# A change to a kernel

A Trainium2 kernel in raw Bass. Each change is traced through the code before it is run; then its result is given, and at the end why.

## The inputs

From the reference program:

~~~python
kernel_name = 'mk_gnn_ffn_d1_gnn_r8_68f33d'
~~~

The reference program's inputs, by name, type and shape:

~~~text
x: float32 [6250, 256]
src: int32 [106250]
dst: int32 [106250]
edge_weight: float32 [106250]
L0_gnn_W: float32 [256, 256]
L0_gnn_a1: float32 [256, 1]
L0_gnn_a2: float32 [256, 1]
L0_ffn_W_fx: float32 [256, 512]
L0_ffn_b_fx: float32 [512]
L0_ffn_W_x: float32 [256, 512]
L0_ffn_b_x: float32 [512]
L0_ffn_W_slice: float32 [64, 64]
L0_ffn_b_slice: float32 [64]
L0_ffn_W_q: float32 [64, 64]
L0_ffn_W_k: float32 [64, 64]
L0_ffn_W_v: float32 [64, 64]
L0_ffn_W_out: float32 [512, 256]
L0_ffn_b_out: float32 [256]
L0_ffn_temperature: float32 [1, 8, 1, 1]
~~~

## The kernel

This version passes the check below. Parts that the changes do not touch are left out, as marked.

~~~python
import numpy as np
from contextlib import ExitStack
import concourse.bass as bass
from concourse import mybir
F32 = mybir.dt.float32
BF16 = mybir.dt.bfloat16
I32 = mybir.dt.int32
U8 = mybir.dt.uint8
ALU = mybir.AluOpType
ACT = mybir.ActivationFunctionType
AX = mybir.AxisListType
P = 128
N = 6250
F = 256
E = 106250
NB = -(-N // P)
TAIL = N - (NB - 1) * P
ECOL = E // P
EREST = E - ECOL * P
EC = 832
TQ = 19
T = NB * TQ
OV = -(-(E // P + NB) // 2) * 2
PB = TQ * P + P
LL = NB * PB + OV * P + (EC - ECOL) * P
GC = 32
HC = GC // 2
NG = EC // GC
GS = GC + 1
VB = 2 * NB
G0 = 2
assert NG % 2 == 0 and (NG - G0) * 2 == NB - 1
UG = (5, 10, 15, TQ)
BF = 5
AH = 9
H = 8
G = 64
D = 64
HG = H * G
NP2 = H // 2
GW = F + 1
U = 8
Q = 7
assert NB % Q == 0
EPS = 1e-5
SCALE = float(D) ** -0.5
ds = bass.ds
class Chain:
    def __init__(self, eng, sem):
        self.eng, self.sem, self.n, self.loop, self.per = eng, sem, 0, 0, 0
    def __call__(self, ins):
        ins.then_inc(self.sem, 1)
        self.n += 1
        self.eng.wait_ge(self.sem, self.loop + self.n)
        return self
    def enter(self, i, first, per):
        self.loop = (i - first) * per
    def leave(self, count, per):
        self.loop = 0
        self.n += (count - 1) * per
def build(nc, x, src, dst, ew, W, a1, a2, W_fx, b_fx, W_x, b_x, W_slice, b_slice, W_q, W_k, W_v,
          W_out, b_out, temp, out, gtab, srt, ovs):
    with ExitStack() as ctx:
        def sb(name, shape, dt=F32):
            return ctx.enter_context(nc.sbuf_tensor(name, shape, dt))
        def sem(name):
            return ctx.enter_context(nc.semaphore(name))
        bank = [ctx.enter_context(nc.psum_tensor(f"bank{i}", [P, 512], F32)) for i in range(8)]
        res = sb("res", [P, NB, F])
        big = sb("big", [P, 4 * NB * P])
        swt = big[:, :].rearrange("p (c n) -> p c n", c=4)
        accf = big[:, 0:NB * GW]
        srec = sb("srec", [P, 2, T])
        rows_t = sb("rows", [P, TQ * GW])
        rows = rows_t[:, :].rearrange("p (u w) -> p u w", w=GW)
        S_t = sb("S", [P, TQ * P])
        S = S_t[:, :].rearrange("p (u r) -> p u r", r=P)
        class Carve:
            def __init__(self, t, at, end):
                self.t, self.at, self.end = t, at, end
            def __call__(self, n, dt=F32):
                v = self.t[:, self.at:self.at + n]
                self.at += n
                assert self.at <= self.end
                return v if dt == F32 else v.bitcast(dt)
        carve = Carve(big, NB * GW, 4 * NB * P)
        rowi = carve(EC, I32)
        coli = carve(EC, I32)
# ... lines 89 to 97 left out
        zeros = carve(LL // P)
        cnt, ntf, ctf, base = carve(NB), carve(NB), carve(NB), carve(NB)
        nti = carve(NB, I32)
        first = carve(NB)
        limit = carve(NB)
        jump = carve(NB)
        st6 = carve(6 * NB).rearrange("p (b s) -> p b s", s=6)
        mean = carve(NB)
        var, lnv, rstd, nmr, nwt = carve(NB), carve(NB), carve(NB), carve(NB), carve(NB)
        carve = Carve(rows_t, 0, TQ * GW)
        mask = carve(EC // 4, U8)
        onesb = carve(EC // 2, BF16)
        lower = carve(P)
        lowerb = carve(P // 2, BF16)
        iotab = carve(P // 2, BF16)
        iota1 = carve(P)
        carve = Carve(big, 0, NB * GW)
        hot_s = [carve(HC * P).rearrange("p (j s) -> p j s", s=P) for k in range(2)]
        hot_v = [carve(HC * VB).rearrange("p (j v b) -> p j v b", v=2, b=NB) for k in range(2)]
        GSB = -(-NB * GS // 2)
        flags = [carve(GSB, BF16)[:, 0:NB * GS] for k in range(2)]
        flags3 = [t.rearrange("p (b j) -> p b j", j=GS) for t in flags]
        reset = carve(GSB, BF16)[:, 0:NB * GS]
        run = carve(GSB, BF16)[:, 0:NB * GS]
        run3 = run.rearrange("p (b j) -> p b j", j=GS)
        buckets = carve(NB * GC // 2, BF16).rearrange("p (b j) -> p b j", j=GC)
        prod = carve(NB * GC // 2, BF16).rearrange("p (b j) -> p b j", j=GC)
        cntp = [carve(NB, BF16) for k in range(2)]
        runs = [carve(P)[0:VB, :] for k in range(2)]
        firstc = carve(1)
        over = carve(1)
        oneb = carve(1, BF16)[:, 0:1]
        carve = Carve(rows_t, 0, TQ * GW)
        offi = carve(OV, I32)
        iota_t = carve(OV)
        ge = carve(OV)
        orec = carve(2)
        oreci = carve(1, I32)
        oidx = carve(1, I32)
        olo = carve(2, I32)
        olof = carve(1)
        orow = carve(GW)
        oS = carve(P)
        carve = Carve(S_t, 0, TQ * P)
        Wg = carve(2 * GW).rearrange("p (k w) -> p k w", k=2)
        Gt = carve(2 * GW).rearrange("p (k w) -> p k w", k=2)
        a2b = carve(F)
        xn1 = carve(2 * F).rearrange("p (k f) -> p k f", k=2)
        xT1 = carve(2 * F).rearrange("p (k f) -> p k f", k=2)
        carve = Carve(rows_t, 0, TQ * GW)
        Wfx = carve(2 * HG).rearrange("p (k n) -> p k n", k=2)
        Wo = carve(NP2 * F).rearrange("p (c f) -> p c f", f=F)
        Pm = carve(NP2 * F).rearrange("p (c f) -> p c f", f=F)
        bfx = carve(HG)[0:1, :]
        nbT = carve(HG)[0:1, :]
        bob = carve(F)[0:G, :]
        W3 = carve(3 * P).rearrange("p (i n) -> p i n", n=P)
        carve = Carve(S_t, 0, TQ * P)
        stg = carve(2 * HG).rearrange("p (k n) -> p k n", k=2)
        ot = carve(2 * F).rearrange("p (k f) -> p k f", k=2)
        iota = sb("iota", [P, P])
        iotap = sb("iotap", [P, 1])
        ident = sb("ident", [P, P])
        ones = sb("ones", [P, P])
        valid = sb("valid", [P, NB])
        padf = sb("padf", [P, 1])
        a1b = sb("a1b", [P, F])
        Wxs = sb("Wxs", [P, 2, HG])
        bxs = sb("bxs", [1, HG])
        zrow = sb("zrow", [1, P])
        Ws2 = sb("Ws2", [P, P])
        tb = sb("tb", [P, H])
        bsr = sb("bsr", [1, G])
        bxc = sb("bxc", [P, NP2])
        Wxr = srec[:, :, :].rearrange("p t k -> p (t k)")[:, 0:1024].rearrange("p (k m f) -> p k m f", k=2, m=2)
        WxT = rows_t[:, 2048:2048 + 1024].rearrange("p (c f) -> p c f", f=F)
        novi = sb("novi", [1, 1], I32)
        slowi = sb("slowi", [1, 1], I32)
        idx = sb("idx", [VB, 2], I32)
        ctcol = sb("ctcol", [NB, 1])
        part = sb("part", [P, Q])
        sm = sb("sm", [P, 2, 4])
        hm = sb("hm", [P, 3, H])
        RI, ZD, ZA, EX, LG, LD, VA, LV, RS, NW, NM = range(11)
# ... lines 182 to 184 left out
        def col(n):
            return bc[:, n:n + 1]
        ring_s = sb("ring_s", [P, 2, U], I32)
        ring_r = sb("ring_r", [P, 2, U])
# ... lines 189 to 191 left out
        lof = sb("lof", [P, 2, TQ])
        ovr = sb("ovr", [P, 2, GW])
        ag = sb("ag", [P, GW])
        xn = sb("xn", [P, F])
        xT = sb("xT", [P, F])
# ... lines 197 to 200 left out
        def pairs(t, n=P):
            return t.rearrange("p (c n) -> p c n", n=n)
        MnT = S_t[:, 0:2 * HG].rearrange("p (k n) -> p k n", k=2)
        Mn = S_t[:, 2 * HG:4 * HG].rearrange("p (c f) -> p c f", f=F)
        tokc = pairs(S_t[:, 4 * HG:4 * HG + F], G)
        srf = srec[:, :, :].rearrange("p k t -> p (k t)")
        tokd = pairs(srf[:, 0:HG])
# ... lines 208 to 229 left out
        s_stage = sem("s_stage")
        s_scat = [sem(f"s_scat{k}") for k in range(2)]
        s_pack = sem("s_pack")
        s_flag = sem("s_flag")
        s_base = sem("s_base")
        s_bs = sem("s_bs")
        s_cp = sem("s_cp")
        s_tot = sem("s_tot")
        s_idx0 = sem("s_idx0")
        s_hs = sem("s_hs")
        s_hv = sem("s_hv")
        s_put = sem("s_put")
        s_out = sem("s_out")
        s_run = sem("s_run")
        s_long = sem("s_long")
        s_longt = sem("s_longt")
        s_slow = sem("s_slow")
        s_gen = sem("s_gen")
        s_srec0 = sem("s_srec0")
# ... lines 249 to 276 left out
        s_gx = sem("s_gx")
        s_gt = sem("s_gt")
        s_gd = [sem(f"s_gd{k}") for k in range(2)]
# ... lines 280 to 299 left out
        s_M = sem("s_M")
# ... lines 301 to 322 left out
        LAST = NB - 1
        block = ctx.enter_context(nc.Block())
        @block.sync
        def _(sp):
# ... lines 327 to 336 left out
            for d, s in wloads:
                sp.dma_start(d, s).then_inc(s_w, 16)
            sp.dma_start(res[:, 0:LAST, :], x[0:LAST * P, :].rearrange("(b p) f -> p b f", p=P)).then_inc(s_x, 16)
            sp.dma_start(res[0:TAIL, LAST, :], x[LAST * P:N, :]).then_inc(s_x, 16)
            def store_g(b, k):
                sp.wait_ge(s_gt, b + 1)
                sp.dma_start(gtab[ds(b * P, P), :], Gt[:, k, :]).then_inc(s_gd[k], 16)
            with sp.Fori(0, NB // 2) as i:
                for k in range(2):
# ... lines 346 to 348 left out
            slow = sp.to_reg(sp.value_load(slowi[0:1, 0:1], min_val=0, max_val=1))
            sp.wait_ge(s_run, 16 * NG)
            with sp.If_ne(slow, 0):
                for k in range(2):
# ... lines 353 to 355 left out
            def lists(lo, hi, sem):
                for k in range(2):
                    sp.dma_start(srec[:, k, lo * TQ:hi * TQ].rearrange("p (b t) -> p b t", t=TQ),
                                 srt[k * LL + lo * PB:k * LL + hi * PB, :].rearrange("(b q) o -> b (q o)", q=PB)[:, 0:TQ * P]
                                 .rearrange("b (p t) -> p b t", t=TQ)).then_inc(sem, 16)
# ... lines 361 to 373 left out
            def load_ov(b, k, start=False):
                if not start:
                    sp.wait_ge(s_ev, b - 1)
                sp.dma_start(ovr[:, k, :], ovs[:, ds(b, 1), :].rearrange("p o w -> p (o w)")).then_inc(s_ov[k], 16)
# ... lines 378 to 391 left out
            def store_o(b, k, n=P):
                sp.wait_ge(s_os, b + 1)
                sp.dma_start(out[ds(b * P, n), :], ot[0:n, k, :]).then_inc(s_od[k], 16)
# ... lines 395 to 401 left out
        def _(pool):
# ... lines 403 to 413 left out
            def values(g, k):
                pool.wait_ge(s_flag, g + 1)
                for h in range(2):
                    if not (isinstance(g, int) and g == 0):
                        pool.wait_ge(s_put, g * 2 + h - 1)
                    for i, t in enumerate((packf, ewf)):
                        m = pool.tensor_tensor(hot_v[h][:, :, i, :],
                                               flags3[k][:, :, 1 + h * HC:1 + (h + 1) * HC].rearrange("p b j -> p j b"),
                                               t[:, ds(g * GC + h * HC, HC)].unsqueeze(2).broadcast_to([P, HC, NB]), ALU.mult)
                    m.then_inc(s_hv, 1)
            def send(g, k):
                if isinstance(g, int) and g == 0:
                    pool.wait_ge(s_zdma, 32)
                else:
                    pool.wait_ge(s_run, g * 16)
                pool.wait_ge(s_idx0, g + 1)
                pool.wait_ge(s_out, g + 1)
                pool.sem_inc(s_tick, 1)
                pool.indirect_dma_start(
                    srt[:, :], bass.IndirectOffsetOnAxis(ap=idx[:, k:k + 1], axis=0), runs[k], None).then_inc(s_run, 16)
# ... lines 434 to 460 left out
            with pool.If_ne(slow, 0):
# ... lines 462 to 465 left out
                with pool.Fori(1, EC // (2 * U)) as i:
                    for k in range(2):
                        scatter(i, k)
            pool.wait_ge(s_gd[0], 16 * (NB // 2 + 1))
            pool.wait_ge(s_gd[1], 16 * (NB // 2))
            with pool.If_ne(slow, 0):
                pool.wait_ge(s_nov, 1)
# ... lines 473 to 482 left out
            def gather(b, k, start=False):
                pool.wait_ge(s_idx, b + 1)
                for lo, hi in zip((0,) + UG, UG):
                    if not start:
                        pool.wait_ge(s_seg, b * TQ - TQ + hi)
                        pool.sem_inc(s_tick, 1)
                    for u in range(lo, hi):
                        pool.indirect_dma_start(
                            rows[:, u, :], None, gtab[:, :],
                            bass.IndirectOffsetOnAxis(ap=ring_i[:, k, u:u + 1], axis=0)).then_inc(s_row[u], 16)
            gather(0, 0, True)
            gather(1, 1)
            with pool.Fori(1, NB // 2) as i:
                for k in range(2):
                    gather(i * 2 + k, k)
            gather(LAST, 0)
        @block.vector
        def _(dve):
            step = Chain(dve, s_dve)
            v = nc.vector
            v.memset(rowi[:, ECOL:EC], NB * P)
            v.memset(coli[:, ECOL:EC], 0)
            v.memset(ewf[:, ECOL:EC], 0.0).then_inc(s_clear, 1)
            v.memset(zeros, 0.0).then_inc(s_clear, 1)
            v.memset(res[:, LAST, :], 0.0).then_inc(s_clear, 1)
            v.memset(Ws2[:, :], 0.0).then_inc(s_zero, 1)
            v.memset(zrow[:, :], 0.0).then_inc(s_zs, 1)
            v.memset(reset, 1.0)
            step(v.memset(oneb, 1.0))
            v.memset(reset.rearrange("p (b j) -> p b j", j=GS)[:, :, 0:1], 0.0)
            dve.wait_ge(s_const, 7)
            v.tensor_scalar(ident[:, :], iota[:, :], iotap[:, 0:1], None, ALU.is_equal)
            v.tensor_scalar(lower, iota[:, :], iotap[:, 0:1], None, ALU.is_gt)
            v.tensor_scalar(lowerb, iota[:, :], iotap[:, 0:1], None, ALU.is_gt)
            step(v.tensor_copy(iotab, iota[:, :]))
# ... lines 518 to 523 left out
            step(v.tensor_scalar(padf[:, :], iotap[:, :], float(TAIL), None, ALU.is_ge))
            step(v.tensor_scalar(valid[:, LAST:NB], padf[:, :], -1.0, 1.0, ALU.mult, ALU.add))
            dve.wait_ge(s_edge, 96)
            step(v.tensor_scalar(sloti, rowi, 7, None, ALU.logical_shift_right))
            step(v.tensor_scalar(tmpi, rowi, P - 1, None, ALU.bitwise_and))
            step(v.tensor_copy(hif, sloti))
            step(v.tensor_copy(hib, sloti))
            step(v.scalar_tensor_tensor(tmpi, coli, 7, tmpi, ALU.logical_shift_left, ALU.bitwise_or))
            v.tensor_copy(packf, tmpi).then_inc(s_pack, 1)
            def flag(g, k):
                if not (isinstance(g, int) and g < 2):
                    dve.wait_ge(s_hv, g * 2 - 2)
                v.tensor_tensor(flags3[k][:, :, 1:GS],
                                hib[:, ds(g * GC, GC)].unsqueeze(1).broadcast_to([P, NB, GC]),
                                buckets, ALU.is_equal).then_inc(s_flag, 1)
            def rank(g, k):
                start = isinstance(g, int) and g == 0
                dve.wait_ge(s_bs, g + 1)
                step(v.tensor_tensor_scan(run, reset, flags[k], 0.0, ALU.mult, ALU.add))
                if not (isinstance(g, int) and g < 2):
                    dve.wait_ge(s_tot, g - 1)
                v.tensor_tensor(cntp[k][:, :].rearrange("p (v b) -> p v b", v=2),
                                run3[:, :, GC:GS].rearrange("p b o -> p o b").broadcast_to([P, 2, NB]),
                                flags3[k][:, :, 0:1].rearrange("p b o -> p o b").broadcast_to([P, 2, NB]),
                                ALU.subtract).then_inc(s_cp, 1)
                step(v.tensor_tensor(prod, run3[:, :, 1:GS], flags3[k][:, :, 1:GS], ALU.mult))
                step(v.tensor_reduce(rankf[:, ds(g * GC, GC)], prod.rearrange("p b j -> p j b"), AX.X, ALU.add))
                for h in range(2):
                    if not start:
                        dve.wait_ge(s_put, g * 2 + h - 1)
                    v.tensor_tensor(hot_s[h],
                                    rankf[:, ds(g * GC + h * HC, HC)].unsqueeze(2).broadcast_to([P, HC, P]),
                                    iota1.unsqueeze(1).broadcast_to([P, HC, P]), ALU.is_equal).then_inc(s_hs, 1)
            def place(g, k, last=False):
                dve.wait_ge(s_tot, g + 1)
                if last:
                    return
                if not (isinstance(g, int) and g == 0):
                    dve.wait_ge(s_run, g * 16)
                v.tensor_scalar(idx[:, 1 - k:2 - k], bank[2][0:VB, 0:1], float(TQ * P), firstc[0:VB, :],
                                ALU.min, ALU.add).then_inc(s_idx0, 1)
            flag(0, 0)
            flag(1, 1)
            rank(0, 0)
            place(0, 0)
            flag(2, 0)
            rank(1, 1)
            place(1, 1)
            dve.wait_ge(s_w, 16 * len(wloads))
            for k in range(2):
                step(v.tensor_tensor_reduce(xn1[:, k, :], Wg[:, k, 0:F], a2b, 1.0, 0.0, ALU.mult, ALU.add,
                                            accum_out=Wg[:, k, F:GW]))
            step(v.tensor_scalar(tb[:, :], tb[:, :], 0.1, 5.0, ALU.max, ALU.min))
            step(v.reciprocal(tb[:, :], tb[:, :]))
            dve.wait_ge(s_wxs, 1)
            tbc = tb[:, :].unsqueeze(2)
            for k in range(2):
# ... lines 581 to 589 left out
            def stats(b, view):
                return v.bn_stats(st6[:, ds(b, 1), :].rearrange("p o s -> p (o s)"), view)
            def norm_stats():
                v.tensor_tensor(mean[:, :], st6[:, :, 1], st6[:, :, 4], ALU.add)
# ... lines 594 to 607 left out
                for q in range(Q):
                    stats(i * Q + q, res[:, ds(i * Q + q, 1), :].rearrange("p o f -> p (o f)"))
            step(v.tensor_copy(part[:, 0:1], iota[:, 0:1]))
            norm_stats()
            def gate(b, k, first):
                dve.wait_ge(s_gx, b + 1)
                step(v.tensor_scalar(sm[:, k, 1:2], sm[:, k, 0:1], 1.0, None, ALU.add))
                if not first:
                    dve.wait_ge(s_gd[k], (b - k) * 8)
                step(v.reciprocal(Gt[:, k, F:GW], sm[:, k, 1:2]))
                v.tensor_scalar(Gt[:, k, 0:F], bank[3 + k][:, 0:F], Gt[:, k, F:GW], None,
                                ALU.mult).then_inc(s_gt, 1)
            def both(g, k, i, last=False):
                if not last:
                    flag(g + 1, 1 - k)
                rank(g, k)
                place(g, k, last)
                if i is not None:
                    for j in range(2):
                        gate(i * 2 - 2 + j, j, isinstance(i, int) and i == 1)
            both(G0, 0, None)
            both(G0 + 1, 1, 1)
            n0 = step.n
            with dve.Fori(1, (NG - G0) // 2 - 1) as i:
                step.enter(i, 1, 2 * (2 * 2 + 3))
                for k in range(2):
                    both(i * 2 + (G0 + k), k, i * 2 + k)
            assert step.n - n0 == 2 * (2 * 2 + 3)
            step.leave((NG - G0) // 2 - 2, 2 * (2 * 2 + 3))
            both(NG - 2, 0, NG - 2 - G0)
            both(NG - 1, 1, NG - 1 - G0, True)
            step(v.tensor_reduce(part[:, 0:1], rankf, AX.X, ALU.max))
            step(v.tensor_scalar(part[:, 1:2], part[:, 0:1], float(P), None, ALU.is_gt))
            step(v.tensor_scalar(part[0:VB, 2:3], bank[2][0:VB, 0:1], float(TQ * P), None, ALU.is_gt))
            v.tensor_tensor(part[0:VB, 1:2], part[0:VB, 1:2], part[0:VB, 2:3], ALU.max).then_inc(s_long, 1)
            dve.wait_ge(s_longt, 1)
            step(v.tensor_reduce(part[0:1, 3:4], bank[0][0:1, 0:P], AX.X, ALU.max))
            v.tensor_copy(slowi[:, :], part[0:1, 3:4]).then_inc(s_slow, 1)
            dve.wait_ge(s_slow, 1)
            slow = dve.to_reg(dve.value_load(slowi[0:1, 0:1], min_val=0, max_val=1))
            for j in range(2):
                gate(NB - 3 + j, j, False)
            gate(LAST, 0, False)
            with dve.If_ne(slow, 0):
                gstep = Chain(dve, s_gen)
                dve.wait_ge(s_run, 16 * NG)
                v.memset(accf, 0.0)
                gstep(v.memset(slotf[:, 0:ECOL], 0.0))
                with dve.Fori(0, NB // Q) as i:
                    gstep.enter(i, 0, Q + 1)
                    for q in range(Q):
                        gstep(v.tensor_scalar(scan, hif, iota[:, ds(i * Q + q, 1)], 0.0, ALU.is_equal, ALU.add,
                                              accum_out=part[:, q:q + 1]))
                    gstep(v.tensor_copy(cnt[:, ds(i * Q, Q)], part[:, :]))
                gstep.leave(NB // Q, Q + 1)
                dve.sem_inc(s_cnt, 1)
                gstep(v.tensor_scalar(first[:, :], iota[:, 0:NB], float(PB), None, ALU.mult))
                gstep(v.tensor_scalar(limit[:, :], first[:, :], float(TQ * P), None, ALU.add))
                dve.wait_ge(s_pre, 1)
                gstep(v.tensor_scalar(ntf[:, :], bank[0][:, 64:64 + NB], float(-TQ * P), 0.0, ALU.add, ALU.max))
                gstep(v.tensor_scalar(nti[:, :], ntf[:, :], float(P - 1), None, ALU.add))
                gstep(v.tensor_scalar(nti[:, :], nti[:, :], 7, None, ALU.logical_shift_right))
# ... lines 670 to 675 left out
                gstep(v.tensor_scalar(base[:, :], base[:, :], -1.0, None, ALU.add))
                v.tensor_scalar(novi[:, :], ctf[0:1, NB - 1:NB], 1.0, None, ALU.max).then_inc(s_nov, 1)
                dve.wait_ge(s_nov, 1)
                with dve.Fori(0, NB) as b:
                    gstep.enter(b, 0, 6)
                    gstep(v.tensor_scalar(mask[:, :], hif, iota[:, ds(b, 1)], None, ALU.is_equal))
                    gstep(v.tensor_tensor_scan(scan, onesb[:, :], mask[:, :], base[:, ds(b, 1)], ALU.mult, ALU.add))
# ... lines 683 to 689 left out
            with dve.If_ne(slow, 0):
# ... lines 691 to 708 left out
                with dve.Fori(0, nov) as t:
# ... lines 710 to 719 left out
                    dve.wait_ge(s_oseg, t + 1)
                    v.tensor_tensor(accf[:, ds(off, GW)], accf[:, ds(off, GW)], bank[0][:, 0:GW], ALU.add).then_inc(s_oadd, 1)
                    dve.wait_ge(s_oadd, t + 2)
            step(v.tensor_copy(part[:, :], iota[:, 0:Q]))
            v.tensor_copy(var[:, 0:Q], part[:, :]).then_inc(s_ovd, 1)
            dve.wait_ge(s_srec0, 32)
            def decode(b, k):
                r = pki[:, :]
                step(v.tensor_copy(r, srec[:, 0, ds(b * TQ, TQ)]))
                step(v.tensor_scalar(loi[:, :], r, P - 1, None, ALU.bitwise_and))
                v.tensor_copy(lof[:, k, :], loi[:, :])
                v.tensor_scalar(ring_i[:, k, :], r, 7, None, ALU.logical_shift_right).then_inc(s_idx, 1)
                dve.wait_ge(s_idx, b + 1)
            def select(b, k, lo, hi, start=False):
                for u in range(lo, hi):
                    if not start:
                        dve.wait_ge(s_seg, b * TQ - TQ + u + 1)
                    v.tensor_scalar(S[:, u, :], iota[:, :], lof[:, k, u:u + 1], srec[:, 1, ds(b * TQ + u, 1)],
                                    ALU.is_equal, ALU.mult).then_inc(s_S, 1)
            def feat(b):
                return res[:, ds(b, 1), :].rearrange("p o f -> p (o f)")
            def take(b, k, last):
                dve.wait_ge(s_seg, b * TQ + TQ)
                dve.wait_ge(s_ov[k], (b - k) * 8 + 16)
                v.tensor_tensor(ag[:, :], bank[k][:, 0:GW], ovr[:, k, :], ALU.add).then_inc(s_ev, 1)
                dve.wait_ge(s_ev, b + 1)
                if last:
                    step(v.tensor_tensor(ag[:, F:GW], ag[:, F:GW], padf[:, :], ALU.add))
            def gnn(b):
# ... lines 749 to 753 left out
                dve.wait_ge(s_l1, b * 2 + 2)
                v.scalar_tensor_tensor(col(LD), col(ZD), 0.0, col(LG), ALU.max, ALU.add).then_inc(s_l2, 1)
                dve.wait_ge(s_rel, b + 1)
                step(v.tensor_tensor(pos[:, :], pos[:, :], feat(b), ALU.add))
# ... lines 758 to 770 left out
            def heads(t):
                return t.rearrange("p (h g) -> p h g", g=G)
            def softmax(b, start=False):
                dve.wait_ge(s_lm, b + 1)
                step(v.tensor_reduce(hm[:, 0, :], heads(bank[4][:, :]), AX.X, ALU.max))
                v.tensor_tensor(heads(lg[:, :]), heads(bank[4][:, :]),
                                hm[:, 0, :].unsqueeze(2).broadcast_to([P, H, G]), ALU.subtract).then_inc(s_ls, 1)
                dve.wait_ge(s_le, b + 1)
                step(v.tensor_reduce(hm[:, 1, :], heads(lg[:, :]), AX.X, ALU.add))
                step(v.reciprocal(hm[:, 2, :], hm[:, 1, :]))
                if not start:
                    dve.wait_ge(s_M, b)
                v.tensor_tensor(heads(sw[:, :]), heads(lg[:, :]),
                                hm[:, 2, :].unsqueeze(2).broadcast_to([P, H, G]), ALU.mult).then_inc(s_sw, 1)
            def main(b, k, left, start=False):
                if left >= 1:
                    select(b + 1, 1 - k, AH, TQ)
                take(b, k, left == 0)
                if left >= 2:
                    decode(b + 2, k)
                gnn(b)
                if left >= 2:
                    select(b + 2, k, 0, AH)
                if left == 0:
                    v.memset(W3[:, :, :], 0.0).then_inc(s_w3z, 1)
                softmax(b, start)
# ... lines 797 to 799 left out
            select(1, 1, 0, AH)
            n0 = step.n
            main(0, 0, 2, True)
            main(1, 1, 2)
            per = step.n - n0
            dve.wait_ge(s_srec1, 32)
            with dve.Fori(1, NB // 2 - 1) as i:
                step.enter(i, 1, per)
                for k in range(2):
                    main(i * 2 + k, k, 2)
            step.leave(NB // 2 - 2, per)
            main(NB - 3, 0, 2)
            main(NB - 2, 1, 1)
            main(NB - 1, 0, 0)
            dve.wait_ge(s_M, NB)
            for t in (tokd, qd, vd, ad):
                v.memset(t[:, :, :], 0.0)
            step(v.tensor_scalar(nrm[:, 0, :], bank[5][:, 0:NP2], 1e-5, None, ALU.add))
            step(v.reciprocal(nrm[:, 1, :], nrm[:, 0, :]))
            step(v.tensor_tensor(nrm[:, 2, :], bank[5][:, 0:NP2], nrm[:, 1, :], ALU.mult))
            for c in range(NP2):
                m = v.tensor_scalar(Mn[:, c, :], bank[2 + c // 2][:, (c % 2) * F:(c % 2 + 1) * F], nrm[:, 1, c:c + 1], None,
                                    ALU.mult)
            m.then_inc(s_mic, 1)
            mid = [0]
            def waitmid():
                mid[0] += 1
                dve.wait_ge(s_mid, mid[0])
# ... lines 828 to 830 left out
            v.tensor_copy(nbT, bank[6][0:1, :]).then_inc(s_mic, 1)
            def halves(dst, psum, last=None):
                w = psum.rearrange("p (c n) -> p c n", n=P)
                v.tensor_copy(dst[0:G, :, 0:G], w[0:G, :, 0:G])
                return v.tensor_copy(dst[G:P, :, G:P], w[G:P, :, G:P])
            waitmid()
            halves(tokd, bank[7][:, :])
# ... lines 838 to 845 left out
            sc = bank[7][:, 0:NP2 * G].rearrange("p (c n) -> p c n", n=G)
            step(v.tensor_reduce(nrm[:, 0, :], sc, AX.X, ALU.max))
            v.tensor_tensor(al[:, :, :], sc, nrm[:, 0, :].unsqueeze(2).broadcast_to([P, NP2, G]),
                            ALU.subtract).then_inc(s_mic, 1)
            dve.wait_ge(s_mia, 1)
            step(v.tensor_reduce(nrm[:, 1, :], al[:, :, :], AX.X, ALU.add))
            step(v.reciprocal(nrm[:, 2, :], nrm[:, 1, :]))
            for lo in (0, G):
                m = v.tensor_tensor(ad[lo:lo + G, :, lo:lo + G], al[lo:lo + G, :, :],
# ... lines 855 to 865 left out
            def result(b, k, first):
                dve.wait_ge(s_o, b + 1)
                if not first:
                    dve.wait_ge(s_od[k], (b - k) * 8)
                v.tensor_tensor(ot[:, k, :], bank[4 + k][:, 0:F], feat(b), ALU.add).then_inc(s_os, 1)
# ... lines 871 to 877 left out
        def _(act):
# ... lines 879 to 884 left out
            def guess(n, d, t, v):
                act.wait_ge(s_var, n)
                step(a.activation(t, v, ACT.Ln))
                a.activation(d, t, ACT.Exp, scale=-0.5).then_inc(s_rs0, 1)
            def front(g, k):
                act.wait_ge(s_base, g + 1)
                if not (isinstance(g, int) and g < 2):
                    act.wait_ge(s_cp, g - 1)
                a.copy(flags3[k][:, :, 0:1].rearrange("p b o -> p (b o)"), bank[0][:, 0:NB]).then_inc(s_bs, 1)
            def runs_out(g, k):
                act.wait_ge(s_put, g * 2 + 2)
                if not (isinstance(g, int) and g < 2):
                    act.wait_ge(s_run, g * 16 - 16)
                a.copy(runs[k], bank[1 + 4 * k][0:VB, 0:P]).then_inc(s_out, 1)
            def xnorm(b, k, first):
                if not first:
                    act.wait_ge(s_xt, b - 1)
                a.activation(xn1[:, k, :], res[:, ds(b, 1), :].rearrange("p o f -> p (o f)"), ACT.Identity,
                             bias=nmr[:, ds(b, 1)], scale=rstd[:, ds(b, 1)]).then_inc(s_xn, 1)
            def xtrans(b, k, first):
                act.wait_ge(s_xt, b + 1)
                if not first:
                    act.wait_ge(s_gm, b - 1)
                a.copy(xT1[:, k, :], bank[6 + k][:, 0:F]).then_inc(s_xc, 1)
            def gate(b, k, first):
                act.wait_ge(s_gm, b + 1)
                if not first:
                    act.wait_ge(s_gt, b - 1)
                a.activation(sm[:, k, 0:1], bank[3 + k][:, F:GW], ACT.Exp, scale=-1.0).then_inc(s_gx, 1)
            def both(g, k, i, last=False):
                first = isinstance(i, int) and i == 0
                if not first:
                    for j in range(2):
                        gate(i * 2 - 2 + j, j, isinstance(i, int) and i == 1)
                for j in range(2):
                    xnorm(i * 2 + j, j, first)
                if not last:
                    front(g + 1, 1 - k)
                runs_out(g - 1, 1 - k)
                for j in range(2):
                    xtrans(i * 2 + j, j, first)
            front(0, 0)
            front(1, 1)
            runs_out(0, 0)
            front(2, 0)
            guess(1, rstd[:, :], lnv[:, :], nwt[:, :])
            act.wait_ge(s_rs, 1)
            both(G0, 0, 0)
            both(G0 + 1, 1, 1)
            with act.Fori(1, (NG - G0) // 2 - 1) as i:
                for k in range(2):
                    both(i * 2 + (G0 + k), k, i * 2 + k)
            both(NG - 2, 0, NG - 2 - G0)
            both(NG - 1, 1, NG - 1 - G0, True)
            for j in range(2):
                gate(NB - 3 + j, j, False)
            runs_out(NG - 1, 1)
            xnorm(LAST, 0, False)
            xtrans(LAST, 0, False)
            gate(LAST, 0, False)
            def main(b, start=False):
                act.wait_ge(s_z1, b + 1)
                a.activation(col(EX), col(ZA), ACT.Exp).then_inc(s_l1, 1)
                act.wait_ge(s_l1, b * 2 + 1)
                a.activation(col(LG), col(EX), ACT.Ln, bias=1.0).then_inc(s_l1, 1)
                if not start:
                    act.wait_ge(s_x1, b)
                a.activation(pos[:, :], ag[:, 0:F], ACT.Relu, scale=col(RI)).then_inc(s_rel, 1)
                act.wait_ge(s_l2, b + 1)
                a.activation(neg[:, :], neg[:, :], ACT.Exp, scale=col(LD)).then_inc(s_ex, 1)
                step.n = 1
                step.loop = b
                guess(b + 2, col(RS), col(LV), col(VA))
                act.wait_ge(s_rs, b + 2)
                if not start:
                    act.wait_ge(s_M, b)
                a.activation(xn[:, :], res[:, ds(b, 1), :].rearrange("p o f -> p (o f)"), ACT.Identity,
                             bias=col(NM), scale=col(RS)).then_inc(s_xn, 1)
                if not start:
                    keep(b - 1)
                act.wait_ge(s_xt, b + NB + 1)
                if not start:
                    act.wait_ge(s_lm, b)
                a.copy(xT[:, :], bank[6][:, 0:F]).then_inc(s_xc, 1)
                act.wait_ge(s_ls, b + 1)
                a.activation(lg[:, :], lg[:, :], ACT.Exp).then_inc(s_le, 1)
            def keep(b):
                act.wait_ge(s_wt, b + 1)
                a.copy(swt[:, :, ds(b * P, P)], bank[7][:, :].rearrange("p (c n) -> p c n", n=P)).then_inc(s_wc, 1)
# ... lines 974 to 976 left out
            with act.Fori(1, NB) as b:
                main(b)
            keep(LAST)
            act.wait_ge(s_mic, 5)
            a.activation(al[:, :, :], al[:, :, :], ACT.Exp, scale=SCALE).then_inc(s_mia, 1)
            act.wait_ge(s_mic, 9)
            def load(b, k, first):
                if not first:
                    act.wait_ge(s_o, b - 1)
                a.copy(stg[:, k, :].rearrange("p (c n) -> p c n", n=P), swt[:, :, ds(b * P, P)]).then_inc(s_wl, 1)
# ... lines 987 to 993 left out
        def _(pe):
            def mm(o, l, r, start=True, stop=True):
                return nc.tensor.matmul(o, l, r, start=start, stop=stop, skip_group_check=True)
# ... lines 997 to 1008 left out
            def above(g, k):
                pe.wait_ge(s_flag, g + 1)
                if not (isinstance(g, int) and g == 0):
                    pe.wait_ge(s_bs, g)
                for j in range(GC):
                    m = mm(bank[0][:, 0:NB], lowerb, flags3[k][:, :, 1 + j], j == 0, j == GC - 1)
                m.then_inc(s_base, 1)
            def put(g, k, h):
                pe.wait_ge(s_hv, g * 2 + h + 1)
                pe.wait_ge(s_hs, g * 2 + h + 1)
                if h == 0 and not (isinstance(g, int) and g < 2):
                    pe.wait_ge(s_out, g - 1)
                for j in range(HC):
                    m = mm(bank[1 + 4 * k][0:VB, 0:P], hot_v[h][:, j, :, :].rearrange("p v b -> p (v b)"), hot_s[h][:, j, :],
                           h == 0 and j == 0, h == 1 and j == HC - 1)
                m.then_inc(s_put, 1)
            def total(g, k):
                pe.wait_ge(s_cp, g + 1)
                if not (isinstance(g, int) and g == 0):
                    pe.wait_ge(s_idx0, g + 1)
                mm(bank[2][0:VB, 0:1], cntp[k], oneb, isinstance(g, int) and g == 0, False).then_inc(s_tot, 1)
            def transposes(n, src, ps):
                pe.wait_ge(s_xn, n + 1)
                for c in range(2):
                    t = nc.tensor.transpose(ps[:, c * P:(c + 1) * P], src[:, c * P:(c + 1) * P], ident[:, :])
                t.then_inc(s_xt, 1)
            def xtrans(b, k, first):
                if not first:
                    pe.wait_ge(s_xc, b - 1)
                transposes(b, xn1[:, k, :], bank[6 + k])
            def support(b, k, first):
                pe.wait_ge(s_xc, b + 1)
                if not first:
                    pe.wait_ge(s_gt, b - 1)
                mm(bank[3 + k][:, 0:GW], xT1[:, k, 0:P], Wg[:, 0, :], True, False)
                mm(bank[3 + k][:, 0:GW], xT1[:, k, P:F], Wg[:, 1, :], False, True).then_inc(s_gm, 1)
            def both(g, k, i, last=False):
                first = isinstance(i, int) and i == 0
                if not last:
                    above(g + 1, 1 - k)
                for j in range(2):
                    xtrans(i * 2 + j, j, first)
                total(g, k)
                put(g, k, 0)
                for j in range(2):
                    support(i * 2 + j, j, first)
                put(g, k, 1)
            above(0, 0)
            above(1, 1)
            total(0, 0)
            put(0, 0, 0)
            put(0, 0, 1)
            above(2, 0)
            total(1, 1)
            pe.wait_ge(s_wxd, 1)
            put(1, 1, 0)
            put(1, 1, 1)
            both(G0, 0, 0)
            both(G0 + 1, 1, 1)
            with pe.Fori(1, (NG - G0) // 2 - 1) as i:
                for k in range(2):
                    both(i * 2 + (G0 + k), k, i * 2 + k)
            both(NG - 2, 0, NG - 2 - G0)
            both(NG - 1, 1, NG - 1 - G0, True)
            pe.wait_ge(s_long, 1)
            nc.tensor.transpose(bank[0][0:1, 0:P], part[:, 1:2], ident[:, :]).then_inc(s_longt, 1)
            xtrans(LAST, 0, False)
            support(LAST, 0, False)
            pe.wait_ge(s_slow, 1)
            slow = pe.to_reg(pe.value_load(slowi[0:1, 0:1], min_val=0, max_val=1))
            with pe.If_ne(slow, 0):
# ... lines 1080 to 1088 left out
                    m = mm(bank[1 + c][0:1, 0:w], ones[0:NB, 0:1], ge[0:NB, c * w:(c + 1) * w])
                m.then_inc(s_gs, 1)
                pe.wait_ge(s_off, 1)
                with pe.Fori(0, nov) as t:
                    pe.wait_ge(s_orow, t * 16 + 16)
                    pe.wait_ge(s_oS, t * 4 + 4)
                    pe.wait_ge(s_oadd, t + 1)
                    mm(bank[0][:, 0:GW], oS, orow).then_inc(s_oseg, 1)
            pe.wait_ge(s_zs, 1)
            pe.wait_ge(s_wxd, 1)
            pe.wait_ge(s_ovd, 1)
            for c in (2, 3, 5):
                m = mm(bank[c][:, :], zrow[0:1, 0:P], bxs[:, :], True, False)
            m.then_inc(s_mz, 1)
            def segment(b, k, lo, hi, start=False):
                for u in range(lo, hi):
                    pe.wait_ge(s_row[u], b * 16 + 16)
                    pe.wait_ge(s_S, b * TQ + u + 1)
                    if u == 0 and not start:
                        pe.wait_ge(s_ev, b - 1)
                    mm(bank[k][:, 0:GW], S[:, u, :], rows[:, u, :], u == 0, u == TQ - 1).then_inc(s_seg, 1)
            def logits(b, start=False):
                if not start:
                    pe.wait_ge(s_ls, b)
                pe.wait_ge(s_xc, b + NB + 1)
                mm(bank[4][:, :], ones[0:1, :], bxs[:, :], True, False)
                mm(bank[4][:, :], xT[:, 0:P], Wxs[:, 0, :], False, False)
                mm(bank[4][:, :], xT[:, P:F], Wxs[:, 1, :], False, True).then_inc(s_lm, 1)
            def sums(b, start=False):
                pe.wait_ge(s_sw, b + 1)
                if not start:
                    pe.wait_ge(s_wc, b)
                for c in range(NP2):
                    t = nc.tensor.transpose(bank[7][:, c * P:(c + 1) * P], sw[:, c * P:(c + 1) * P], ident[:, :])
                t.then_inc(s_wt, 1)
                for c in range(NP2):
                    w = sw[:, c * P:(c + 1) * P]
                    mm(bank[2 + c // 2][:, (c % 2) * F:(c % 2 + 1) * F], w, xn[:, :], False, False)
                    m = mm(bank[5][:, c:c + 1], w, valid[:, ds(b, 1)], False, False)
                m.then_inc(s_M, 1)
            def main(b, k, left, start=False, second=False):
                if left:
                    segment(b + 1, 1 - k, 0, 4, start)
                if not start:
                    sums(b - 1, second)
                if left:
                    segment(b + 1, 1 - k, 4, 10)
                transposes(b + NB, xn[:, :], bank[6][:, 0:F])
                if left:
                    segment(b + 1, 1 - k, 10, 12)
                logits(b, start)
                if left:
                    segment(b + 1, 1 - k, 12, TQ)
# ... lines 1142 to 1150 left out
            def waitmic(n=1):
                mic[0] += n
                pe.wait_ge(s_mic, mic[0])
# ... lines 1154 to 1192 left out
            def product(b, k, first):
                pe.wait_ge(s_wl, b + 1)
                if not first:
                    pe.wait_ge(s_os, b - 1)
                for c in range(NP2):
                    m = mm(bank[4 + k][:, 0:F], stg[:, k, c * P:(c + 1) * P], Pm[:, c, :], c == 0, c == NP2 - 1)
                m.then_inc(s_o, 1)
# ... lines 1200 to 1205 left out
_INS = ['x', 'src', 'dst', 'edge_weight', 'L0_gnn_W', 'L0_gnn_a1', 'L0_gnn_a2', 'L0_ffn_W_fx', 'L0_ffn_b_fx',
        'L0_ffn_W_x', 'L0_ffn_b_x', 'L0_ffn_W_slice', 'L0_ffn_b_slice', 'L0_ffn_W_q', 'L0_ffn_W_k', 'L0_ffn_W_v',
        'L0_ffn_W_out', 'L0_ffn_b_out', 'L0_ffn_temperature']
def kernel(**inputs):
# ... lines 1210 to 1215 left out
    for name in _INS:
        a = _np.ascontiguousarray(inputs[name])
        arrays[f"in_{name}_dram"] = a
        args.append(nc.dram_tensor(f"in_{name}_dram", a.shape, _mybir.dt.from_np(a.dtype), kind="ExternalInput").ap())
    out = nc.dram_tensor("out_0_dram", (N, F), F32, kind="ExternalOutput").ap()
    gtab = nc.dram_tensor("gated_rows_dram", (NB * P, GW), F32, kind="Internal").ap()
    srt = nc.dram_tensor("sorted_edges_dram", (2 * LL, 1), F32, kind="Internal").ap()
    ovs = nc.dram_tensor("overflow_sums_dram", (P, NB, GW), F32, kind="Internal").ap()
# ... lines 1224 to 1227 left out
~~~

## The check

Each version is built for the chip and then run in the instruction-level simulator with its race detector on. The run must end, and the outputs must be finite and agree with the reference within bounds. A version can fail by a data race, a semaphore race, a deadlock, NaN or inf, wrong values, a read of memory that it has not written, or a refusal by the build. The simulator fills memory that was never written with NaN and refuses most reads of bytes that still belong to an earlier tile. The race detector takes semaphore waits and drains, with what follows from them, as order. Queue order serves between TensorE's matmuls and transposes, except in the row-tile case below; on another engine it does not order a compute instruction's write after an earlier compute instruction's read, whatever the distance. It also counts as data races, when nothing orders them, two engines on one PSUM bank and 32-partition quadrant, reads included; two matmuls from different row tiles of one tiling mode into one bank and quadrant; and two Pool instructions in which different Q7 cores both read or both write the same 16 partitions, the cores being counted from each operand's start partition. A wait on an engine's compute instruction covers its earlier compute instructions. Most reads of SBUF or PSUM bytes last written under another tensor's name are refused, padding included.

## Change 1, to the kernel above

~~~diff
--- before.py
+++ after.py
@@ -18,7 +18,7 @@
 ECOL = E // P
 EREST = E - ECOL * P
 EC = 832
-TQ = 19
+TQ = 18
 T = NB * TQ
 OV = -(-(E // P + NB) // 2) * 2
 PB = TQ * P + P
@@ -71,10 +71,12 @@
         swt = big[:, :].rearrange("p (c n) -> p c n", c=4)
         accf = big[:, 0:NB * GW]
         srec = sb("srec", [P, 2, T])
-        rows_t = sb("rows", [P, TQ * GW])
-        rows = rows_t[:, :].rearrange("p (u w) -> p u w", w=GW)
-        S_t = sb("S", [P, TQ * P])
-        S = S_t[:, :].rearrange("p (u r) -> p u r", r=P)
+        RW = max(TQ * GW, 4736)
+        SW = max(TQ * P, 2308)
+        rows_t = sb("rows", [P, RW])
+        rows = rows_t[:, 0:TQ * GW].rearrange("p (u w) -> p u w", w=GW)
+        S_t = sb("S", [P, SW])
+        S = S_t[:, 0:TQ * P].rearrange("p (u r) -> p u r", r=P)
         class Carve:
             def __init__(self, t, at, end):
                 self.t, self.at, self.end = t, at, end
@@ -104,7 +106,7 @@
         st6 = carve(6 * NB).rearrange("p (b s) -> p b s", s=6)
         mean = carve(NB)
         var, lnv, rstd, nmr, nwt = carve(NB), carve(NB), carve(NB), carve(NB), carve(NB)
-        carve = Carve(rows_t, 0, TQ * GW)
+        carve = Carve(rows_t, 0, RW)
         mask = carve(EC // 4, U8)
         onesb = carve(EC // 2, BF16)
         lower = carve(P)
@@ -127,7 +129,7 @@
         firstc = carve(1)
         over = carve(1)
         oneb = carve(1, BF16)[:, 0:1]
-        carve = Carve(rows_t, 0, TQ * GW)
+        carve = Carve(rows_t, 0, RW)
         offi = carve(OV, I32)
         iota_t = carve(OV)
         ge = carve(OV)
@@ -138,13 +140,13 @@
         olof = carve(1)
         orow = carve(GW)
         oS = carve(P)
-        carve = Carve(S_t, 0, TQ * P)
+        carve = Carve(S_t, 0, SW)
         Wg = carve(2 * GW).rearrange("p (k w) -> p k w", k=2)
         Gt = carve(2 * GW).rearrange("p (k w) -> p k w", k=2)
         a2b = carve(F)
         xn1 = carve(2 * F).rearrange("p (k f) -> p k f", k=2)
         xT1 = carve(2 * F).rearrange("p (k f) -> p k f", k=2)
-        carve = Carve(rows_t, 0, TQ * GW)
+        carve = Carve(rows_t, 0, RW)
         Wfx = carve(2 * HG).rearrange("p (k n) -> p k n", k=2)
         Wo = carve(NP2 * F).rearrange("p (c f) -> p c f", f=F)
         Pm = carve(NP2 * F).rearrange("p (c f) -> p c f", f=F)
@@ -152,7 +154,7 @@
         nbT = carve(HG)[0:1, :]
         bob = carve(F)[0:G, :]
         W3 = carve(3 * P).rearrange("p (i n) -> p i n", n=P)
-        carve = Carve(S_t, 0, TQ * P)
+        carve = Carve(S_t, 0, SW)
         stg = carve(2 * HG).rearrange("p (k n) -> p k n", k=2)
         ot = carve(2 * F).rearrange("p (k f) -> p k f", k=2)
         iota = sb("iota", [P, P])
@@ -161,6 +163,7 @@
         ones = sb("ones", [P, P])
         valid = sb("valid", [P, NB])
         padf = sb("padf", [P, 1])
+        zcol = sb("zcol", [P, 1])
         a1b = sb("a1b", [P, F])
         Wxs = sb("Wxs", [P, 2, HG])
         bxs = sb("bxs", [1, HG])
@@ -236,6 +239,8 @@
         s_cp = sem("s_cp")
         s_tot = sem("s_tot")
         s_idx0 = sem("s_idx0")
+        s_prod = sem("s_prod")
+        s_gr = sem("s_gr")
         s_hs = sem("s_hs")
         s_hv = sem("s_hv")
         s_put = sem("s_put")
@@ -505,6 +510,7 @@
             v.memset(ewf[:, ECOL:EC], 0.0).then_inc(s_clear, 1)
             v.memset(zeros, 0.0).then_inc(s_clear, 1)
             v.memset(res[:, LAST, :], 0.0).then_inc(s_clear, 1)
+            v.memset(zcol[:, :], 0.0)
             v.memset(Ws2[:, :], 0.0).then_inc(s_zero, 1)
             v.memset(zrow[:, :], 0.0).then_inc(s_zs, 1)
             v.memset(reset, 1.0)
@@ -536,7 +542,7 @@
                 v.tensor_tensor(flags3[k][:, :, 1:GS],
                                 hib[:, ds(g * GC, GC)].unsqueeze(1).broadcast_to([P, NB, GC]),
                                 buckets, ALU.is_equal).then_inc(s_flag, 1)
-            def rank(g, k):
+            def rank(g, k, i=None):
                 start = isinstance(g, int) and g == 0
                 dve.wait_ge(s_bs, g + 1)
                 step(v.tensor_tensor_scan(run, reset, flags[k], 0.0, ALU.mult, ALU.add))
@@ -546,7 +552,10 @@
                                 run3[:, :, GC:GS].rearrange("p b o -> p o b").broadcast_to([P, 2, NB]),
                                 flags3[k][:, :, 0:1].rearrange("p b o -> p o b").broadcast_to([P, 2, NB]),
                                 ALU.subtract).then_inc(s_cp, 1)
-                step(v.tensor_tensor(prod, run3[:, :, 1:GS], flags3[k][:, :, 1:GS], ALU.mult))
+                v.tensor_tensor(prod, run3[:, :, 1:GS], flags3[k][:, :, 1:GS], ALU.mult).then_inc(s_prod, 1)
+                if i is not None:
+                    gates(i - 1, isinstance(i, int) and i == 1)
+                dve.wait_ge(s_prod, g + 1)
                 step(v.tensor_reduce(rankf[:, ds(g * GC, GC)], prod.rearrange("p b j -> p j b"), AX.X, ALU.add))
                 for h in range(2):
                     if not start:
@@ -554,10 +563,8 @@
                     v.tensor_tensor(hot_s[h],
                                     rankf[:, ds(g * GC + h * HC, HC)].unsqueeze(2).broadcast_to([P, HC, P]),
                                     iota1.unsqueeze(1).broadcast_to([P, HC, P]), ALU.is_equal).then_inc(s_hs, 1)
-            def place(g, k, last=False):
+            def place(g, k):
                 dve.wait_ge(s_tot, g + 1)
-                if last:
-                    return
                 if not (isinstance(g, int) and g == 0):
                     dve.wait_ge(s_run, g * 16)
                 v.tensor_scalar(idx[:, 1 - k:2 - k], bank[2][0:VB, 0:1], float(TQ * P), firstc[0:VB, :],
@@ -565,10 +572,9 @@
             flag(0, 0)
             flag(1, 1)
             rank(0, 0)
+            flag(2, 0)
             place(0, 0)
-            flag(2, 0)
             rank(1, 1)
-            place(1, 1)
             dve.wait_ge(s_w, 16 * len(wloads))
             for k in range(2):
                 step(v.tensor_tensor_reduce(xn1[:, k, :], Wg[:, k, 0:F], a2b, 1.0, 0.0, ALU.mult, ALU.add,
@@ -614,28 +620,31 @@
                 step(v.tensor_scalar(sm[:, k, 1:2], sm[:, k, 0:1], 1.0, None, ALU.add))
                 if not first:
                     dve.wait_ge(s_gd[k], (b - k) * 8)
-                step(v.reciprocal(Gt[:, k, F:GW], sm[:, k, 1:2]))
-                v.tensor_scalar(Gt[:, k, 0:F], bank[3 + k][:, 0:F], Gt[:, k, F:GW], None,
-                                ALU.mult).then_inc(s_gt, 1)
+                v.reciprocal(Gt[:, k, F:GW], sm[:, k, 1:2]).then_inc(s_gr, 1)
+            def gates(i, first):
+                dve.wait_ge(s_gx, i * 2 + 2)
+                step(v.tensor_scalar(sm[:, :, 1:2], sm[:, :, 0:1], 1.0, None, ALU.add))
+                if not first:
+                    for k in range(2):
+                        dve.wait_ge(s_gd[k], i * 16)
+                v.reciprocal(Gt[:, :, F:GW], sm[:, :, 1:2]).then_inc(s_gr, 2)
             def both(g, k, i, last=False):
                 if not last:
                     flag(g + 1, 1 - k)
-                rank(g, k)
-                place(g, k, last)
-                if i is not None:
-                    for j in range(2):
-                        gate(i * 2 - 2 + j, j, isinstance(i, int) and i == 1)
+                place(g - 1, 1 - k)
+                rank(g, k, i)
             both(G0, 0, None)
             both(G0 + 1, 1, 1)
             n0 = step.n
             with dve.Fori(1, (NG - G0) // 2 - 1) as i:
-                step.enter(i, 1, 2 * (2 * 2 + 3))
+                step.enter(i, 1, 2 * 3)
                 for k in range(2):
                     both(i * 2 + (G0 + k), k, i * 2 + k)
-            assert step.n - n0 == 2 * (2 * 2 + 3)
-            step.leave((NG - G0) // 2 - 2, 2 * (2 * 2 + 3))
+            assert step.n - n0 == 2 * 3
+            step.leave((NG - G0) // 2 - 2, 2 * 3)
             both(NG - 2, 0, NG - 2 - G0)
             both(NG - 1, 1, NG - 1 - G0, True)
+            dve.wait_ge(s_tot, NG)
             step(v.tensor_reduce(part[:, 0:1], rankf, AX.X, ALU.max))
             step(v.tensor_scalar(part[:, 1:2], part[:, 0:1], float(P), None, ALU.is_gt))
             step(v.tensor_scalar(part[0:VB, 2:3], bank[2][0:VB, 0:1], float(TQ * P), None, ALU.is_gt))
@@ -645,8 +654,7 @@
             v.tensor_copy(slowi[:, :], part[0:1, 3:4]).then_inc(s_slow, 1)
             dve.wait_ge(s_slow, 1)
             slow = dve.to_reg(dve.value_load(slowi[0:1, 0:1], min_val=0, max_val=1))
-            for j in range(2):
-                gate(NB - 3 + j, j, False)
+            gates(NB // 2 - 1, False)
             gate(LAST, 0, False)
             with dve.If_ne(slow, 0):
                 gstep = Chain(dve, s_gen)
@@ -811,9 +819,9 @@
             main(NB - 3, 0, 2)
             main(NB - 2, 1, 1)
             main(NB - 1, 0, 0)
-            dve.wait_ge(s_M, NB)
             for t in (tokd, qd, vd, ad):
                 v.memset(t[:, :, :], 0.0)
+            dve.wait_ge(s_M, NB)
             step(v.tensor_scalar(nrm[:, 0, :], bank[5][:, 0:NP2], 1e-5, None, ALU.add))
             step(v.reciprocal(nrm[:, 1, :], nrm[:, 0, :]))
             step(v.tensor_tensor(nrm[:, 2, :], bank[5][:, 0:NP2], nrm[:, 1, :], ALU.mult))
@@ -909,8 +917,12 @@
             def gate(b, k, first):
                 act.wait_ge(s_gm, b + 1)
                 if not first:
-                    act.wait_ge(s_gt, b - 1)
+                    act.wait_ge(s_gr, b - 1)
                 a.activation(sm[:, k, 0:1], bank[3 + k][:, F:GW], ACT.Exp, scale=-1.0).then_inc(s_gx, 1)
+            def gated(b, k):
+                act.wait_ge(s_gr, b + 1)
+                a.activation(Gt[:, k, 0:F], bank[3 + k][:, 0:F], ACT.Identity, bias=zcol[:, 0:1],
+                             scale=Gt[:, k, F:GW]).then_inc(s_gt, 1)
             def both(g, k, i, last=False):
                 first = isinstance(i, int) and i == 0
                 if not first:
@@ -922,6 +934,9 @@
                     front(g + 1, 1 - k)
                 runs_out(g - 1, 1 - k)
                 for j in range(2):
+                    if not first:
+                        gated(i * 2 - 2 + j, j)
+                for j in range(2):
                     xtrans(i * 2 + j, j, first)
             front(0, 0)
             front(1, 1)
@@ -940,8 +955,11 @@
                 gate(NB - 3 + j, j, False)
             runs_out(NG - 1, 1)
             xnorm(LAST, 0, False)
+            for j in range(2):
+                gated(NB - 3 + j, j)
             xtrans(LAST, 0, False)
             gate(LAST, 0, False)
+            gated(LAST, 0)
             def main(b, start=False):
                 act.wait_ge(s_z1, b + 1)
                 a.activation(col(EX), col(ZA), ACT.Exp).then_inc(s_l1, 1)
@@ -1050,9 +1068,9 @@
                     xtrans(i * 2 + j, j, first)
                 total(g, k)
                 put(g, k, 0)
+                put(g, k, 1)
                 for j in range(2):
                     support(i * 2 + j, j, first)
-                put(g, k, 1)
             above(0, 0)
             above(1, 1)
             total(0, 0)
@@ -1095,6 +1113,7 @@
                     pe.wait_ge(s_oadd, t + 1)
                     mm(bank[0][:, 0:GW], oS, orow).then_inc(s_oseg, 1)
             pe.wait_ge(s_zs, 1)
+            pe.wait_ge(s_gt, NB)
             pe.wait_ge(s_wxd, 1)
             pe.wait_ge(s_ovd, 1)
             for c in (2, 3, 5):
~~~

### Trace

1. Hunks in order.
- `TQ` 19 to 18: `T` = 882, `PB` = 2432, `UG` = (5, 10, 15, 18), plus `srec`, `lof`, `srt`.
- `RW`, `SW` size `rows_t`, `S_t` and their carves.
- New `zcol` with a memset; new `s_prod`, `s_gr`.
- `rank`: `prod` signals `s_prod`, and `gates` runs between `prod` and its reduction.
- `place` loses `last` and moves one group later; `flag(2, 0)` moves before `place(0, 0)`.
- `gate` splits: DVE writes column F of `Gt`, ACT `gated` writes the 256 columns from banks 3 and 4.
- The chain count becomes 6; `s_tot` NG is waited after the loop.
- Four memsets move before `s_M` NB.
- ACT gets `gated` calls; `gate` waits `s_gr`.
- PE: `put(g, k, 1)` before `support`; `s_gt` NB before the zero matmuls.

2. Sizes. The last `rows_t` carve is 1024 + 1024 + 1024 + 512 + 512 + 256 + 384 = 4736, exactly `RW`; 18*257 = 4626 would be short. The overflow carve is 3*880 + 392 = 3032. The `S_t` carve is 514 + 514 + 256 + 512 + 512 = 2308, exactly `SW`. `tokc` ends at 2304. `Wxr` needs 1024 of 1764 `srec` columns. The printed `tokd` needs 512. Other views over `srf` are in unprinted lines 208 to 229: any ending between 1764 and 1862 would no longer fit; nothing printed shows one. Total SBUF falls.

3. Capacity. A block now holds 18*128 = 2304 list entries against a mean near 2176. Could a full block lose edges? `part[0:VB, 2:3]` compares the count with `float(TQ * P)` and sets `slow`, and the slow path uses `TQ` and `PB` symbolically. `segment(…, 12, TQ)` and `select(…, AH, TQ)` also follow. The list rows have PB - TQ*P = 128 spare entries, as before. Part of `scatter` is left out; no value is guessed.

4. `place` shift. `place(g - 1, 1 - k)` writes `idx[:, k]`, which `send(g, k)` reads after `s_idx0` g+1. One initial increment plus place(0..g-1) makes g+1. The previous reader of that column is send(g-2), covered by `s_run` (g-1)*16. `total(g)` waits `s_idx0` g+1, so bank 2 is read by place(g-1) before it is accumulated again. At the end, place(24) runs in both(25); place(25) never ran before either, and the new `dve.wait_ge(s_tot, NG)` replaces its wait. Counts agree.

5. Does `flag(2, 0)` overwrite flags that are still read? It waits `s_hv` 2 (values(0) done); rank(0) waited `s_bs` 1, which follows above(0); `prod` finished by its chained reduction and `s_prod` 1. All readers are done. No cycle: send(g) needs put(g) and so values(g), hence Pool has issued values(g) by then, and `flag(g+2)` needs only that.

6. `s_prod`: one increment per rank, wait g+1. The reduction of group g is chained before prod of g+1. The cntp read of `run` and `flags` is earlier on DVE than prod, so the `s_prod` wait covers it before the next scan. Closed.

7. Chain: per `both`, scan, gates' add and reduce are three steps, 6 per trip. The assert and `leave` use 6. In the trip before the loop `both(G0, 0, None)` has only two, outside the counted range.

8. `gates` indices. both(3, i=1) runs gates(0); loop i = 1..10 gives both indices 2..21, so gates 1..20; the tail gives 21 and 22; then gates(23) and gate(48). Blocks 0 to 48 are each done once. `s_gr` reads 2, 4, …, 48, 49. It rises by 2 on a reciprocal. The Trainium skill speaks of compute semaphores incrementing by 1, but in contrast to DMA's 16; a refusal of 2 is not stated. Every waiter uses at-least, and only DVE increments.

9. Same-engine hazards in `gates`: the add of gates(i) writes `sm[:, :, 1:2]`, which the reciprocal of gates(i-1) read, and that reciprocal is not chained. ACT gate(2i+1) waits `s_gr` 2i, met only by that reciprocal, and DVE waits `s_gx` 2i+2. For gate(48): ACT waits 47, met only by the jump to 48. Ordered.

10. `Gt`. Reciprocal of gates(i) waits `s_gd[k]` 16i, so i stores per slot have finished reading. A store waits `s_gt`, so old `gated` reads of the scale are done as well. ACT `gated(b)` waits `s_gr` b+1, inheriting that wait before writing 0:F. The store waits `s_gt` b+1, set after the ACT write and, through `s_gr`, after column F. The bias `zcol` was memset earlier on DVE than any `s_gr` increment, so ACT's read is of written bytes. Scale and bias are both [P, 1] SBUF operands, legal for ACT.

11. Banks 3 and 4. support(b) waits `s_gt` b-1, hence `gated(b-2)` done, which is after ACT's Exp read. DVE no longer reads them there. The final zero matmuls write banks 2, 3, 5; bank 3's last reader is now ACT `gated(48)`, and the added `pe.wait_ge(s_gt, NB)` orders it. Bank 5's runs_out(25) is earlier on ACT.

12. Deadlock. Middle trip g, i = g-2: DVE rank(g) waits `s_gx` 2i, from ACT at the head of both(g), from PE `support` in both(g-1). It waits `s_gd` 16(i-1), from ACT `gated` in both(g-1), from rank(g-1). PE total(g) needs `s_cp` g+1, given before gates. put(g, 0) needs hot_s after gates, none of which needs PE beyond both(g-1). put(g, 1) before support(g): DVE's second hot_s waits `s_put` 2g, from put(g, 0). ACT `gated` in both(g) needs gates(i-1), then xtrans frees support. No cycle. Tail: PE xtrans(48) waits `s_xn` 49, issued before gated(46); support(48) waits `s_gt` 47, from gated(46), from gates(23); gate(48) waits `s_gd[0]` 384 = 24 stores. It closes.

13. DVE leaves gate(48) before ACT writes `Gt`. Could `select` overwrite `S_t` columns 514 to 1027 too soon? DVE's old order already had to follow the last store's read of the same bytes, and that store now follows `gated`. The wait is `dve.wait_ge(s_srec0, 32)`, whose DMAs are issued in unprinted lines (361 to 373), but any order after the store covers ACT as well.

14. Moved memsets of `tokd`, `qd`, `vd`, `ad` ahead of `s_M` 49. `tokd` is in `srec`; its last readers are the selects, whose results PE consumed under `s_S`, and take(48) waited `s_seg` 49*18 = 882. So `tokd` is safe. `qd`, `vd`, `ad` are defined in unprinted lines: if one lay on `sw`, `xn` or `lg`, sums(48) or DVE's own read would be unordered. Room in `srec` suffices for three such views (1536 of 1764), the fourth unplaced. This remains open, without a printed conflict.

15. Weighing. The printed lines give no certain fault. The riskiest printed access is ACT's write and DMA read of `Gt`, closed by `act.wait_ge(s_gr, b + 1)` and `dve.wait_ge(s_gd[k], i * 16)`. Remaining doubt is the hidden placement of the moved memsets, where a data race would be met, and hidden `srf` widths. The forecast is a pass, with moderate confidence.

Verdict before the run: it passes the check (chance of passing: 70 in 100).

### Result

The version passed the check.

## Why change 1 passed

A near version failed with a data race:

~~~text
PsumBankConflict: PSUM bank conflict (core 0): PE WRITE(bank3) and the earlier Activation READ(bank3) both use PSUM bank 3, partitions 0-31, and nothing orders them: the earlier instruction is Activation instruction #252 and engine PE is only synchronized with Activation instructions through #251.
Prior Instruction I-3272 : ACT Activation wait:S[s_gr]>=49 out=[dt.float32@S_set+514:[[2308, 128], [1, 256]]] in=[dt.float32@bank3_set:[[512, 128], [1, 256]], dt.float32@zcol_set:[[1, 128], [1, 1]], dt.float32@S_set+770:[[2308, 128], [1, 1]], 0] func=ActivationFunctionType.Identity  update:S[s_gt]++1
[cut]
~~~

From that version to this one:

~~~diff
--- before.py
+++ after.py
@@ -1114,4 +1114,5 @@
                     mm(bank[0][:, 0:GW], oS, orow).then_inc(s_oseg, 1)
             pe.wait_ge(s_zs, 1)
+            pe.wait_ge(s_gt, NB)
             pe.wait_ge(s_wxd, 1)
             pe.wait_ge(s_ovd, 1)
~~~

The easiest place to break is the hand-over of PSUM bank 3 to the matmuls `for c in (2, 3, 5)`. The change gives the last read of that bank to ACT: `gated(LAST, 0)` waits for `s_gr` 49, reads `bank[3 + k][:, 0:F]` and signals `s_gt`. Before the change DVE made that read, so `pe.wait_ge(s_ovd, 1)`, which DVE signals later, covered it.

After the move `s_ovd` carries less. DVE waited for `s_gx`, so PE learns only of ACT's Exp in `gate(LAST, 0, False)`, likely the message's #251. #252 is the Identity read, waiting `S[s_gr]>=49`. The near version differs by one line, and the detector reported PE's bank 3 write against that read on partitions 0-31. The added `pe.wait_ge(s_gt, NB)` needs 49 increments, the last from `gated(LAST, 0)`.

The rule, in the check and the message: two engines on one bank and quadrant need a semaphore order. The Trainium skill's PSUM page also calls this a hardware error on trn2. The bank 5 write is covered too, as `runs_out(NG - 1, 1)` is earlier on ACT. A chip run of the near version: not run.

The trace in hindsight. The forecast was right. Step 11 decided it: it named ACT's `gated(48)` as bank 3's last reader and the added `s_gt` wait as its order, which the near run confirms; step 15 ranked `Gt` as riskier.

Step 12 is false at "waits `s_put` 2g, from put(g, 0)". For h = 1 the wait is g*2 + 1 - 1 = 2g, which put(g-1, 1) already meets; put(g, 0) brings 2g+1. Its finding of no cycle stands.

Step 14 is false at "its last readers are the selects". `tokd` is `srf[:, 0:HG]`, the first 512 columns of `srec[:, 0, :]`, which `decode` reads; `select` reads `srec[:, 1, …]`, columns 882 on. `decode`'s copy is chained by `step` on DVE, so its finding that `tokd` is safe stands.

Step 13 rested on left-out lines, and steps 2 and 14 left doubts on the unprinted views over `srf` and the places of `qd`, `vd`, `ad`. The pass settles these for this check, and the increment of 2 in step 8. The initial increment in step 4 is also unprinted.

To carry over. When a change moves the last read of a PSUM bank to another engine, check that the next writer of that bank waits on something that covers that read, such as a semaphore which that read itself or a later compute instruction of its engine signals, since the old wait may cover only the new reader's earlier instruction.
